# A change to a kernel

A Trainium2 kernel in raw Bass. Each change is traced through the code before it is run; then its result is given, and at the end why.

## The inputs

The reference program's inputs, by name, type and shape:

~~~text
x: float32 [16, 112, 256]
ctx_1024: float32 [16, 375, 256]
L0_xattn_Wq: float32 [256, 256]
L0_xattn_bq: float32 [256]
L0_xattn_Wk: float32 [256, 256]
L0_xattn_bk: float32 [256]
L0_xattn_Wv: float32 [256, 256]
L0_xattn_bv: float32 [256]
L0_ffn_w_router: float32 [256, 8]
L0_ffn_w_gating: float32 [256, 8]
L0_ffn_w_gate: float32 [8, 256, 1024]
L0_ffn_w_up: float32 [8, 256, 1024]
L0_ffn_w_down: float32 [8, 1024, 256]
~~~

## The kernel

This version passes the check below. Parts that the changes do not touch are left out, as marked.

~~~python
import concourse.bass as bass
from concourse import mybir
from contextlib import ExitStack
def xattn_ffn_kernel(nc, x, ctx, wq, bq, wk, bk, wv, bv, w_router, w_gating, w_gate, w_up, w_down, out):
    fp32, fp32r = mybir.dt.float32, mybir.dt.float32r
    ALU, ACT, AX = mybir.AluOpType, mybir.ActivationFunctionType, mybir.AxisListType
    B, TQ, D = x.shape
    TK = ctx.shape[1]
    E, _, F = w_gate.shape
    P = 128
    DK = D // P
    KT = 3
    KP = TK // KT
    SK = TK + TK % 2
    PAIRS = B // 2
    TP = 2 * TQ
    T = B * TQ
    CH = 4
    TC = T // CH
    BC = B // CH
    HALVES = 2
    FH = F // HALVES
    FT = FH // P
    STEPS = HALVES * CH * FT
    LAG = 2
    HS = 4
    EARLY = 2 * FT
    SCALE = float(D) ** -0.5
    EPS = 1e-5
    TEMP = 0.1
    DMA = 16
# ... lines 32 to 37 left out
    cw_dram = nc.dram_tensor("cw_dram", (E, T), fp32).ap()
    es = ExitStack()
    with es:
        def sb(name, shape, dt=fp32):
            return es.enter_context(nc.sbuf_tensor(name, shape, dt))
        def sem(name):
            return es.enter_context(nc.semaphore(name))
        def at_least(engine, semaphore, count):
            if not isinstance(count, int) or count > 0:
                engine.wait_ge(semaphore, count)
        ident = sb("ident", [P, P])
# ... lines 49 to 91 left out
        mv2 = sb("mv2", [TQ, 2, 2])
# ... lines 93 to 132 left out
        ps = es.enter_context(nc.psum_tensor("ps", [P, 8, 512], fp32))
# ... lines 134 to 152 left out
        ps_y = [ps[0:TQ, 4 + 2 * i:6 + 2 * i, :] for i in range(2)]
        x_parts = [sem(f"x_part{i}") for i in range(4)]
        weights_in, biases_in, router_in = [sem("wq_in"), sem("wk_in")], sem("biases_in"), sem("router_in")
        wv_in, bv_in = sem("wv_in"), sem("bv_in")
# ... lines 157 to 169 left out
        stats1_done, xn_done = sem("stats1_done"), sem("xn_done")
        stats2_done, xn2_done = sem("stats2_done"), sem("xn2_done")
        top_done, top_all_done, neg_top_done, mass_inverted = sem("top_done"), sem("top_all_done"), sem("neg_top_done"), sem("mass_inverted")
        x1_done, logits_done = sem("x1_done"), sem("logits_done")
        norm_step, bias1_done, bias2_done = sem("norm_step"), sem("bias1_done"), sem("bias2_done")
# ... lines 175 to 184 left out
        def inside(p):
            return not isinstance(p, int) or 0 <= p < PAIRS
        def three(w_high, w_low, m_high, m_low):
            return [(w_high, m_high), (w_high, m_low), (w_low, m_high)]
        def accumulate(dst, passes, first=True, last=True):
            for i, (w, m) in enumerate(passes):
                ins = nc.tensor.matmul(dst, w, m, start=first and i == 0, stop=last and i == len(passes) - 1)
            return ins
        def low(dst, src, high):
            return nc.vector.tensor_tensor(dst, src, high.bitcast(fp32), ALU.subtract)
        def half_weights(parts, half):
            gate = parts[:, half, 0, :].rearrange("p (k f) -> p k f", k=DK)
            up = parts[:, half, 1, :].rearrange("p (k f) -> p k f", k=DK)
            down = parts[:, half, 2, :].rearrange("p (t d) -> p t d", t=FT)
            return gate, up, down
        pieces = [(i, slice(j * 512, (j + 1) * 512)) for i in range(3) for j in range(DK * FH // 512)]
        block = es.enter_context(nc.Block())
        @block.sync
        def _(sp):
            for i, src in enumerate((wq, wk)):
                sp.dma_start(wqk_raw[i], src.rearrange("(k p) n -> p k n", p=P)).then_inc(weights_in[i], DMA)
            sp.dma_start(xs[:, 0:2, :], x_v[:, 0:2, :]).then_inc(x_parts[0], DMA)
            with nc.allow_non_contiguous_dma("a few short rows"):
                for i, src in enumerate((bq, bk)):
                    sp.dma_start(b_raw[:, i, :], src.rearrange("(k p) -> p k", p=P)).then_inc(biases_in, DMA)
            sp.dma_start(ctx_raw, ctx_v[0]).then_inc(ctx_in, DMA)
            sp.dma_start(xs[:, 2:4, :], x_v[:, 2:4, :]).then_inc(x_parts[1], DMA)
            sp.dma_start(bv_all, bv[None, :].broadcast_to((TQ, D))).then_inc(bv_in, DMA)
            sp.dma_start(wv_raw, wv.rearrange("(k p) n -> p k n", p=P)).then_inc(wv_in, DMA)
            with nc.allow_non_contiguous_dma("a few short rows"):
                for i, src in enumerate((w_router, w_gating)):
                    sp.dma_start(wr_raw[:, :, i * E:(i + 1) * E], src.rearrange("(k p) n -> p k n", p=P)).then_inc(router_in, DMA)
            sp.dma_start(xs[:, 4:8, :], x_v[:, 4:8, :]).then_inc(x_parts[2], DMA)
            def load_ctx(p):
                sp.wait_ge(ct_ready, 2 * p)
                sp.dma_start(ctx_raw, ctx_v[p]).then_inc(ctx_in, DMA)
            def load_nat(p):
                sp.wait_ge(cn_lo_done, 2 * p)
                sp.dma_start(ctx_nat[:], ctx_v[p]).then_inc(nat_in, DMA)
            def keep_input(p):
                sp.wait_ge(st_hi_done, p + 1)
                sp.wait_ge(st_lo_done, p + 1)
                sp.dma_start(h_in_hi[:, :, bass.ds(p * TP, TP)].bitcast(fp32), st_hi[:, :, :].bitcast(fp32)).then_inc(h_in_done, DMA)
                sp.dma_start(h_in_lo[:, :, bass.ds(p * TP, TP)].bitcast(fp32), st_lo[:, :, :].bitcast(fp32)).then_inc(h_in_done, DMA)
            def load_weights(e, half):
                at_least(sp, w_done, 2 * e + half)
                for i, v in enumerate((gate_v, up_v)):
                    sp.dma_start(w_raw[:, i, :].rearrange("p (k f) -> p k f", k=DK), v[e, half]).then_inc(w_in, DMA)
                sp.dma_start(w_raw[:, 2, :].rearrange("p (t d) -> p t d", t=FT), down_v[e, half]).then_inc(w_in, DMA)
            def load_cw(e, c):
                sp.dma_start(cw_all[:, c * TC:(c + 1) * TC],
                             cw_dram[e, c * TC:(c + 1) * TC][None, :].broadcast_to((P, TC))).then_inc(cw_in[c], DMA)
            sp.dma_start(ctx_nat[:], ctx_v[0]).then_inc(nat_in, DMA)
            sp.dma_start(xs[:, 8:B, :], x_v[:, 8:B, :]).then_inc(x_parts[3], DMA)
            load_ctx(1)
            load_weights(0, 0)
# ... lines 241 to 256 left out
                load_cw(0, c)
            with sp.Fori(0, E - 1) as e:
                load_weights(e + 1, 0)
                load_weights(e + 1, 1)
                for c in range(CH):
                    sp.wait_ge(part_done, 2 * CH * e + CH + c + 1)
                    load_cw(e + 1, c)
            for c in range(CH):
                sp.wait_ge(y_done, c + 1)
                sp.dma_start(out_v[:, c * BC:(c + 1) * BC, :], xs[:, c * BC:(c + 1) * BC, :]).then_inc(stored, DMA)
            sp.wait_ge(stored, DMA * CH)
        @block.gpsimd
        def _(pool):
            nc.gpsimd.memset(ident[:], 0.0).then_inc(zeros_set, 1)
            nc.gpsimd.memset(eps_c[:], EPS)
            nc.gpsimd.memset(power_c[:], -0.5)
            nc.gpsimd.memset(zero_c[:], 0.0)
            nc.gpsimd.memset(ones[:], 1.0)
            if SK > TK:
                for t in (ct_hi, ct_lo):
                    nc.gpsimd.memset(t[:, :, :, TK:SK].bitcast(fp32), 0.0)
            pool.wait_ge(zeros_set, 1)
            nc.gpsimd.affine_select(out=ident[:], in_=ident[:], compare_op=ALU.not_equal, fill=1.0, base=0,
                                    pattern=[[-1, P]], channel_multiplier=1).then_inc(consts_set, 1)
            pool.wait_ge(consts_set, 1)
            def norm_terms(mv, var, root, shift, bias, n, steps, done):
                nc.gpsimd.tensor_tensor(var, mv[:, :, 1], eps_c[:, 0:n], ALU.add).then_inc(norm_step, 1)
                pool.wait_ge(norm_step, steps + 1)
                nc.gpsimd.tensor_tensor(root, var, power_c[:, 0:n], ALU.pow).then_inc(norm_step, 1)
                pool.wait_ge(norm_step, steps + 2)
                nc.gpsimd.tensor_tensor(shift, mv[:, :, 0], root, ALU.mult).then_inc(norm_step, 1)
                pool.wait_ge(norm_step, steps + 3)
                nc.gpsimd.tensor_tensor(bias, zero_c[:, 0:n], shift, ALU.subtract).then_inc(done, 1)
            def norm2_terms(p, steps):
                pool.wait_ge(stats2_done, p + 1)
                norm_terms(mv2[:], var2[:], rstd2[:], shift2[:], bias2[:], 2, steps, bias2_done)
            def low_ctx(p):
                for b in range(2):
                    pool.wait_ge(cn_hi_done, 2 * p + b + 1)
                    nc.gpsimd.tensor_tensor(cn_lo[:, bass.ds(p % 2, 1), b, :, :], ctx_nat[:, b, :].rearrange("p (s t d) -> p s t d", s=1, t=KT),
                                            cn_hi[:, bass.ds(p % 2, 1), b, :, :].bitcast(fp32), ALU.subtract).then_inc(cn_lo_done, 1)
            def add_bv(p):
                pool.wait_ge(xn_done, p + 1)
                for b in range(2):
                    rows = xs[:, bass.ds(2 * p + b, 1), :]
                    ins = nc.gpsimd.tensor_tensor(rows, rows, bv_all[:, None, :], ALU.add)
                ins.then_inc(bv_added, 1)
            def low_weights(e, half, some=pieces):
                n = 2 * e + half
                pool.wait_ge(w_hi_done if some[-1] == pieces[-1] else w_hi_begun, n + 1)
                for i, s in some:
                    ins = nc.gpsimd.tensor_tensor(w_lo[:, half, i, s], w_raw[:, i, s], w_hi[:, half, i, s].bitcast(fp32), ALU.subtract)
                if some[-1] == pieces[-1]:
                    ins.then_inc(w_done, 1)
            def pair(p):
                if inside(p - 2):
                    norm2_terms(p - 2, 3 * (p + 2))
                if inside(p + 1):
                    add_bv(p + 1)
                if inside(p):
                    low_ctx(p)
            def norm1_terms(i, rows, stats):
                pool.wait_ge(stats1_done, stats)
                norm_terms(mv1[:, rows], var1[:, rows], rstd1[:, rows], shift1[:, rows], bias1[:, rows],
                           rows.stop - rows.start, 3 * i, bias1_done)
            norm1_terms(0, slice(0, 2), 1)
            norm1_terms(1, slice(2, 4), 2)
            norm1_terms(2, slice(4, 8), 4)
            pool.wait_ge(bv_in, DMA)
            add_bv(0)
            pair(0)
            low_weights(0, 0, pieces[:3])
            pair(1)
            norm1_terms(3, slice(8, B), 6)
            low_weights(0, 0, pieces[3:])
            norm2_terms(0, 12)
            add_bv(3)
            low_ctx(2)
            with pool.Fori(3, PAIRS - 2) as p:
                pair(p)
            for p in range(PAIRS - 2, PAIRS + 2):
                pair(p)
            def add_part(k, c):
                pool.wait_ge(part_done, k + 1)
                at_least(pool, acc_done, k - 2 * CH + 1)
                a = acc[:, :, c * TC:(c + 1) * TC]
                nc.gpsimd.tensor_tensor(a, a, part[:, c % 2, :, :], ALU.add).then_inc(acc_done, 1)
            def expert(e, first=False, last=False):
                if not first:
                    add_part(2 * CH * e - 1, CH - 1)
                low_weights(e, 1)
                if not first:
                    for c in range(CH):
                        add_part(2 * CH * e + c, c)
                if not last:
                    low_weights(e + 1, 0)
                for c in range(CH - 1):
                    add_part(2 * CH * e + CH + c, c)
            expert(0, first=True)
            with pool.Fori(1, E - 1) as e:
                expert(e)
            expert(E - 1, last=True)
        @block.scalar
        def _(sc):
            def norm1(p):
                for b in range(2):
                    i = bass.ds(2 * p + b, 1)
                    ins = nc.scalar.activation(xn[:, b, :], xs[:, i, :], ACT.Identity, bias=bias1[:, i], scale=rstd1[:, i])
                ins.then_inc(xn_done, 1)
            def norm2(p):
                sc.wait_ge(bias2_done, p + 1)
                for b in range(2):
                    ins = nc.scalar.activation(xn2[:, b, :], xs[:, bass.ds(2 * p + b, 1), :], ACT.Identity,
                                               bias=bias2[:, b:b + 1], scale=rstd2[:, b:b + 1])
                ins.then_inc(xn2_done, 1)
            def xt_high(p):
                sc.wait_ge(xt_ready, p + 1)
                nc.scalar.copy(xt_hi[:], ps_x).then_inc(xt_hi_done, 1)
            def ct_high(p, b):
                sc.wait_ge(ct_ready, 2 * p + b + 1)
                nc.scalar.copy(ct_hi[:, b, :, 0:TK], ps_c).then_inc(ct_hi_done, 1)
            def q_high(p):
                sc.wait_ge(q_ready, p + 1)
                for j in range(DK):
                    ins = nc.scalar.activation(q_hi[:, j, :], ps_x[:, j, :], ACT.Identity, bias=qbias[:, j:j + 1])
                ins.then_inc(q_hi_done, 1)
            def exponentials(p):
                sc.wait_ge(neg_top_done, p + 1)
                for b in range(2):
                    nc.scalar.activation(probs[:, b, :], ps_s[b][:, 0:TK], ACT.Exp, bias=neg_top[:, b:b + 1],
                                         accum_out=mass[:, b:b + 1]).then_inc(probs_done, 1)
            def pt_high(p, b):
                sc.wait_ge(pt_ready, 2 * p + b + 1)
                nc.scalar.copy(pt_hi[:, b, :, :], ps_p[b]).then_inc(pt_hi_done, 1)
            def normalise(p):
                sc.wait_ge(mix_ready, p + 1)
                sc.wait_ge(mass_inverted, p + 1)
                for b in range(2):
                    ins = nc.scalar.activation(mix[:, b, :], ps_a[:, b, :], ACT.Identity, scale=inv_mass[:, b:b + 1])
                ins.then_inc(mix_done, 1)
            def at_high(p):
                sc.wait_ge(at_ready, p + 1)
                nc.scalar.copy(at_hi[:], ps_at).then_inc(at_hi_done, 1)
            def st_high(p):
                sc.wait_ge(x2t_ready, p + 1)
                at_least(sc, h_in_done, 2 * DMA * p)
                nc.scalar.copy(st_hi[:], ps_x2).then_inc(st_hi_done, 1)
            def cn_high(p):
                sc.wait_ge(nat_in, DMA * (p + 1))
                at_least(sc, mix_ready, p - 1)
                for b in range(2):
                    nc.scalar.copy(cn_hi[:, bass.ds(p % 2, 1), b, :, :],
                                   ctx_nat[:, b, :].rearrange("p (s t d) -> p s t d", s=1, t=KT)).then_inc(cn_hi_done, 1)
            def high_weights(e, half, some=pieces):
                n = 2 * e + half
                sc.wait_ge(w_in, 3 * DMA * (n + 1))
                at_least(sc, down_ready, CH * (n - 1))
                for i, s in some:
                    ins = nc.scalar.copy(w_hi[:, half, i, s], w_raw[:, i, s])
                ins.then_inc(w_hi_done if some[-1] == pieces[-1] else w_hi_begun, 1)
            def activate(e, s):
                n = STEPS * e + s
                sc.wait_ge(gate_ready, n + 1)
                at_least(sc, hid_done, n - 1)
                nc.scalar.activation(act[:, s % 2, :], ps_g[s % 2], ACT.Silu).then_inc(act_done, 1)
                sc.wait_ge(hid_done, n + 1)
                nc.scalar.copy(hs[:, 0, s % HS, :], hid[:, s % 2, :]).then_inc(hid_hi_done, 1)
            for i, hi in enumerate((wqt_hi, wkt_hi)):
                sc.wait_ge(wt_ready, i + 1)
                nc.scalar.copy(hi, ps_wt[i]).then_inc(wt_hi_done, 1)
            sc.wait_ge(bias1_done, 1)
            norm1(0)
            sc.wait_ge(m_ready, 1)
            nc.scalar.mul(m_hi[:], ps_m, SCALE).then_inc(m_hi_done, 1)
            xt_high(0)
            ct_high(0, 0)
            sc.wait_ge(vb_done, 1)
            q_high(0)
            sc.wait_ge(bias1_done, 2)
            sc.wait_ge(q_bk_done, 1)
            norm1(1)
            ct_high(0, 1)
            sc.wait_ge(wv_in, DMA)
            nc.scalar.copy(wv_hi[:], wv_raw).then_inc(wv_hi_done, 1)
            sc.wait_ge(router_in, 2 * DMA)
            nc.scalar.copy(wr_hi[:], wr_raw[:]).then_inc(wv_hi_done, 1)
            def pair(p):
                if inside(p - 1):
                    pt_high(p - 1, 0)
                    pt_high(p - 1, 1)
                if inside(p + 1):
                    xt_high(p + 1)
                if inside(p):
                    cn_high(p)
                if inside(p + 1):
                    ct_high(p + 1, 0)
                if inside(p - 2):
                    norm2(p - 2)
                if inside(p):
                    exponentials(p)
                if inside(p - 1):
                    normalise(p - 1)
                if inside(p + 1):
                    ct_high(p + 1, 1)
                if inside(p - 1):
                    at_high(p - 1)
                if inside(p - 1) and not inside(p - 2):
                    high_weights(0, 0, pieces[3:])
                if inside(p - 2):
                    st_high(p - 2)
                if not inside(p + 1):
                    activate(0, 0)
                if inside(p + 1):
                    q_high(p + 1)
                if not inside(p + 1):
                    activate(0, 1)
                if inside(p + 2):
                    sc.wait_ge(bias1_done, 4 if inside(p - 2) else 3)
                    sc.wait_ge(q_bk_done, p + 2)
                    norm1(p + 2)
            pair(0)
            high_weights(0, 0, pieces[:3])
            pair(1)
            with sc.Fori(2, PAIRS - 2) as p:
                pair(p)
            for p in range(PAIRS - 2, PAIRS):
                pair(p)
            last_pair = PAIRS - 1
            pt_high(last_pair, 0)
            pt_high(last_pair, 1)
            activate(0, 2)
            normalise(last_pair)
            at_high(last_pair)
            activate(0, 3)
            norm2(last_pair - 1)
            st_high(last_pair - 1)
            activate(0, 4)
            norm2(last_pair)
            st_high(last_pair)
            activate(0, 5)
            sc.wait_ge(cw_step, 2)
            lgv = lg[:, :, :].rearrange("p (b two) e -> p b two e", two=2)
            nc.scalar.activation(lgv[:, :, 0, :], lgv[:, :, 0, :], ACT.Exp)
            nc.scalar.activation(lgv[:, :, 1, :], lgv[:, :, 1, :], ACT.Exp, scale=1.0 / TEMP).then_inc(lg_exp, 1)
            activate(0, 6)
            activate(0, 7)
            def expert(e, first=False, last=False):
                for s in range(EARLY if first else 0, STEPS):
                    if s == (EARLY if first else LAG):
                        high_weights(e, 1)
                    if s == STEPS // 2 + LAG and not last:
                        high_weights(e + 1, 0)
                    activate(e, s)
            expert(0, first=True)
            with sc.Fori(1, E - 1) as e:
                expert(e)
            expert(E - 1, last=True)
        @block.vector
        def _(ve):
            def stats1(first, end):
                for b in range(first, end):
                    nc.vector.bn_stats(bn1[:, b, :], xs[:, b, :])
                nc.vector.drain()
                for b in range(first, end):
                    ins = nc.vector.bn_aggr(mv1[:, b, :], bn1[:, b, :])
                ins.then_inc(stats1_done, 1)
            def xt_low(p):
                ve.wait_ge(xt_hi_done, p + 1)
                low(xt_lo[:], ps_x, xt_hi[:]).then_inc(xt_lo_done, 1)
            def ct_low(p, b):
                ve.wait_ge(ct_hi_done, 2 * p + b + 1)
                low(ct_lo[:, b, :, 0:TK], ps_c, ct_hi[:, b, :, 0:TK]).then_inc(ct_lo_done, 1)
            def q_low(p):
                ve.wait_ge(q_hi_done, p + 1)
                for j in range(DK):
                    ins = nc.vector.scalar_tensor_tensor(q_lo[:, j, :], ps_x[:, j, :], qbias[:, j:j + 1],
                                                         q_hi[:, j, :].bitcast(fp32), ALU.add, ALU.subtract)
                ins.then_inc(q_lo_done, 1)
            def times_bk(p):
                nc.vector.drain()
                for b in range(2):
                    ins = nc.vector.tensor_tensor_reduce(q_prod[:, b, :], xn[:, b, :], v_row[:], 1.0, 0.0, ALU.mult, ALU.add,
                                                         accum_out=q_bk[:, b:b + 1])
                ins.then_inc(q_bk_done, 1)
            def maxima(p):
                for b in range(2):
                    ve.wait_ge(scores_ready, 2 * p + b + 1)
                    ins = nc.vector.tensor_reduce(top[:, b:b + 1], ps_s[b][:, 0:TK], AX.X, ALU.max)
                ins.then_inc(top_done, 1)
                ve.wait_ge(q_bk_done, p + 1)
                ve.wait_ge(top_done, p + 1)
                nc.vector.scalar_tensor_tensor(top_all[:], q_bk[:], c0[:, 0:1], top[:], ALU.add, ALU.add).then_inc(top_all_done, 1)
                ve.wait_ge(top_all_done, p + 1)
                nc.vector.scalar_tensor_tensor(neg_top[:], q_bk[:], c0[:, 0:1], top_all[:], ALU.add, ALU.subtract).then_inc(neg_top_done, 1)
            def pt_low(p, b):
                ve.wait_ge(pt_hi_done, 2 * p + b + 1)
                low(pt_lo[:, b, :, :], ps_p[b], pt_hi[:, b, :, :]).then_inc(pt_lo_done, 1)
            def invert_mass(p):
                ve.wait_ge(probs_done, 2 * p + 2)
                nc.vector.reciprocal(inv_mass[:], mass[:]).then_inc(mass_inverted, 1)
            def at_low(p):
                ve.wait_ge(at_hi_done, p + 1)
                low(at_lo[:], ps_at, at_hi[:]).then_inc(at_lo_done, 1)
            def st_low(p):
                ve.wait_ge(st_hi_done, p + 1)
                low(st_lo[:], ps_x2, st_hi[:]).then_inc(st_lo_done, 1)
            def residual1(p):
                ve.wait_ge(o_ready, p + 1)
                ve.wait_ge(bv_added, p + 1)
                rows = xs[:, bass.ds(2 * p, 2), :]
                nc.vector.tensor_tensor(rows, rows, ps_o, ALU.add).then_inc(x1_done, 1)
            def stats2(p):
                nc.vector.drain()
                for b in range(2):
                    ins = nc.vector.bn_stats(bn2[:, b, :], xs[:, bass.ds(2 * p + b, 1), :])
                nc.vector.drain()
                for b in range(2):
                    ins = nc.vector.bn_aggr(mv2[:, b, :], bn2[:, b, :])
                ins.then_inc(stats2_done, 1)
            def keep_logits(p):
                ve.wait_ge(logits_ready, p + 1)
                nc.vector.tensor_copy(logits[:, bass.ds(2 * p, 2), :], ps_l).then_inc(logits_done, 1)
            def hidden(e, s):
                n = STEPS * e + s
                ve.wait_ge(act_done, n + 1)
                ve.wait_ge(up_ready, n + 1)
                at_least(ve, hid_hi_done, n - 1)
                nc.vector.tensor_tensor(hid[:, s % 2, :], act[:, s % 2, :], ps_u[s % 2], ALU.mult).then_inc(hid_done, 1)
                ve.wait_ge(hid_hi_done, n + 1)
                low(hs[:, 1, s % HS, :], hid[:, s % 2, :], hs[:, 0, s % HS, :]).then_inc(hid_lo_done, 1)
            nc.vector.memset(lg_f, 0.0).then_inc(lg_cleared, 1)
            ve.wait_ge(x_parts[0], DMA)
            stats1(0, 2)
            ve.wait_ge(biases_in, 2 * DMA)
            nc.vector.tensor_copy(b_split[:, :, :, 0], b_raw[:])
            nc.vector.tensor_tensor(bqk_prod[:], b_raw[:, 0, :], b_raw[:, 1, :], ALU.mult).then_inc(b_hi_done, 1)
            ve.wait_ge(b_hi_done, 1)
            low(b_split[:, :, :, 1], b_raw[:], b_split[:, :, :, 0]).then_inc(b_hi_done, 1)
            for i, (hi, lo) in enumerate(((wqt_hi, wqt_lo), (wkt_hi, wkt_lo))):
                ve.wait_ge(wt_hi_done, i + 1)
                low(lo, ps_wt[i], hi).then_inc(wt_lo_done, 1)
            ve.wait_ge(b_hi_done, 2)
            nc.vector.tensor_copy(bk_cols[:, :, :, :], b_split[:, 1, :, :, None].bitcast(fp32).broadcast_to((P, DK, 2, TQ))).then_inc(b_split_done, 1)
            ve.wait_ge(x_parts[1], DMA)
            stats1(2, 4)
            ve.wait_ge(m_hi_done, 1)
            nc.vector.scalar_tensor_tensor(m_lo[:], ps_m, SCALE, m_hi[:].bitcast(fp32), ALU.mult, ALU.subtract).then_inc(m_lo_done, 1)
            xt_low(0)
            ct_low(0, 0)
            ve.wait_ge(vb_ready, 1)
            nc.vector.tensor_reduce(vb_sum[:], ps_b, AX.X, ALU.add).then_inc(vb_summed, 1)
            nc.vector.tensor_scalar(v_row[:], ps_v, SCALE, None, ALU.mult).then_inc(vb_summed, 1)
            nc.vector.tensor_scalar(c0[:], ps_c0, SCALE, None, ALU.mult)
            ve.wait_ge(vb_summed, 2)
            nc.vector.tensor_scalar(qbias[:], vb_sum[:], SCALE, None, ALU.mult).then_inc(vb_done, 1)
            times_bk(0)
            ve.wait_ge(x_parts[2], DMA)
            stats1(4, 6)
            q_low(0)
            stats1(6, 8)
            ct_low(0, 1)
            def pair(p):
                if inside(p - 1):
                    invert_mass(p - 1)
                    pt_low(p - 1, 0)
                    pt_low(p - 1, 1)
                if inside(p + 1):
                    xt_low(p + 1)
                if inside(p):
                    maxima(p)
                if inside(p + 1):
                    ct_low(p + 1, 0)
                    times_bk(p + 1)
                if not inside(p - 1):
                    ve.wait_ge(x_parts[3], DMA)
                    stats1(8, 12)
                elif not inside(p - 2):
                    stats1(12, B)
                if inside(p - 1):
                    at_low(p - 1)
                if inside(p + 1):
                    ct_low(p + 1, 1)
                if inside(p - 2):
                    st_low(p - 2)
                if not inside(p + 1):
                    hidden(0, 0)
                if inside(p + 1):
                    q_low(p + 1)
                if not inside(p + 1):
                    hidden(0, 1)
                if inside(p - 1):
                    residual1(p - 1)
                if inside(p - 1) and inside(p + 1):
                    stats2(p - 1)
                if inside(p - 2):
                    keep_logits(p - 2)
            pair(0)
            ve.wait_ge(wv_hi_done, 2)
            low(wv_lo[:], wv_raw, wv_hi[:]).then_inc(wv_lo_done, 1)
            low(wr_lo[:], wr_raw[:], wr_hi[:]).then_inc(wv_lo_done, 1)
            pair(1)
            with ve.Fori(2, PAIRS - 2) as p:
                pair(p)
            for p in range(PAIRS - 2, PAIRS):
                pair(p)
            last_pair = PAIRS - 1
            invert_mass(last_pair)
            pt_low(last_pair, 0)
            pt_low(last_pair, 1)
            hidden(0, 2)
            stats2(last_pair - 1)
            at_low(last_pair)
            hidden(0, 3)
            residual1(last_pair)
            st_low(last_pair - 1)
            stats2(last_pair)
            hidden(0, 4)
            keep_logits(last_pair - 1)
            st_low(last_pair)
            hidden(0, 5)
            keep_logits(last_pair)
            lv = logits[:, :, :].rearrange("p b (two e) -> p (b two) e", two=2)
            ve.wait_ge(logits_done, PAIRS)
            nc.vector.tensor_reduce(lg_top[:], lv, AX.X, ALU.max).then_inc(cw_step, 1)
            ve.wait_ge(cw_step, 1)
            nc.vector.tensor_tensor(lg[:], lv, lg_top[:, :, None].broadcast_to((TQ, 2 * B, E)), ALU.subtract).then_inc(cw_step, 1)
            ve.wait_ge(lg_exp, 1)
            nc.vector.tensor_reduce(lg_sum[:], lg[:], AX.X, ALU.add).then_inc(cw_step, 1)
            ve.wait_ge(cw_step, 3)
            nc.vector.reciprocal(lg_top[:], lg_sum[:]).then_inc(cw_step, 1)
            ve.wait_ge(cw_step, 4)
            nc.vector.tensor_tensor(lg[:], lg[:], lg_top[:, :, None].broadcast_to((TQ, 2 * B, E)), ALU.mult).then_inc(cw_step, 1)
            ve.wait_ge(cw_step, 5)
            lgv = lg[:, :, :].rearrange("p (b two) e -> p b two e", two=2)
            nc.vector.tensor_tensor(cw[:], lgv[:, :, 0, :], lgv[:, :, 1, :], ALU.mult).then_inc(cw_step, 1)
            ve.wait_ge(cw_step, 6)
            nc.vector.tensor_reduce(cw_sum[:], cw[:], AX.X, ALU.add).then_inc(cw_step, 1)
            ve.wait_ge(cw_step, 7)
            nc.vector.tensor_scalar(cw_sum[:], cw_sum[:], 1e-9, None, ALU.add).then_inc(cw_step, 1)
            ve.wait_ge(cw_step, 8)
            nc.vector.reciprocal(lg_sum[:, 0:B], cw_sum[:]).then_inc(cw_step, 1)
            ve.wait_ge(cw_step, 9)
            nc.vector.tensor_tensor(cw_t[:, :, :].rearrange("p e b -> p b e"), cw[:],
                                    lg_sum[:, 0:B, None].broadcast_to((TQ, B, E)), ALU.mult).then_inc(cw_ready, 1)
            ve.wait_ge(cw_rows_ready, 1)
            nc.vector.tensor_copy(cw_rows[:], ps_cw).then_inc(cw_rows_done, 1)
            hidden(0, 6)
            hidden(0, 7)
            def expert(e, first=False, last=False):
                for s in range(EARLY if first else 0, STEPS + (LAG if last else 0)):
                    if s < STEPS:
                        hidden(e, s)
                    turn = 2 * FT if first and s == 2 * FT else s - 1 if s % FT == 1 and not (first and s in (1, FT + 1)) else None
                    if turn is not None:
                        i = 0 if s == 2 * FT else turn // FT - 1
                        k, c = 2 * CH * e + i, i % CH
                        ve.wait_ge(down_ready, k + 1)
                        ve.wait_ge(cw_in[c], DMA * ((e if i >= 0 else e - 1) + 1))
                        fresh = first and 0 <= i < CH
                        if not fresh:
                            at_least(ve, acc_done, k - 2 - CH + 1)
                        dst = acc[:, :, c * TC:(c + 1) * TC] if fresh else part[:, c % 2, :, :]
                        nc.vector.tensor_tensor(dst, ps_d[c % 2], cw_all[:, None, c * TC:(c + 1) * TC].broadcast_to((P, DK, TC)),
                                                ALU.mult).then_inc(part_done, 1)
                        if last and i == 2 * CH - 1:
                            ve.wait_ge(part_done, k + 1)
                            ve.wait_ge(acc_done, k - 2 * CH + 1)
                            a = acc[:, :, c * TC:(c + 1) * TC]
                            nc.vector.tensor_tensor(a, a, part[:, c % 2, :, :], ALU.add).then_inc(acc_done, 1)
                    if last and s >= STEPS // 2 + 2 * FT and s % FT == 0:
                        residual2((s - STEPS // 2) // FT - 2)
            def residual2(c):
                ve.wait_ge(y_ready, c + 1)
                rows = xs[:, c * BC:(c + 1) * BC, :].rearrange("p (k b) d -> p k (b d)", k=DK)
                nc.vector.tensor_tensor(rows, rows, ps_y[c % 2], ALU.add).then_inc(y_done, 1)
            expert(0, first=True)
            with ve.Fori(1, E - 1) as e:
                expert(e)
            expert(E - 1, last=True)
            residual2(CH - 1)
        @block.tensor
        def _(pe):
            def transpose_norm(p):
                pe.wait_ge(xn_done, p + 1)
                at_least(pe, q_lo_done, p)
                for b in range(2):
                    for k in range(DK):
                        ins = nc.tensor.transpose(ps_x[:, k, b * TQ:(b + 1) * TQ], xn[:, b, k * P:(k + 1) * P], ident[0:TQ, 0:TQ])
                ins.then_inc(xt_ready, 1)
            def transpose_ctx(p, b):
                pe.wait_ge(ctx_in, DMA * (p + 1))
                at_least(pe, ct_lo_done, 2 * p + b)
                for k in range(DK):
                    for t in range(KT):
                        at = t * D + k * P
                        ins = nc.tensor.transpose(ps_c[:, k, t * KP:(t + 1) * KP], ctx_raw[:, b, at:at + P], ident[0:KP, 0:KP])
                ins.then_inc(ct_ready, 1)
            def queries(p):
                pe.wait_ge(xt_lo_done, p + 1)
                for j in range(DK):
                    cols = slice(j * P, (j + 1) * P)
                    ins = accumulate(ps_x[:, j, :], [t for k in range(DK) for t in
                                                     three(m_hi[:, k, cols], m_lo[:, k, cols], xt_hi[:, k, :], xt_lo[:, k, :])])
                ins.then_inc(q_ready, 1)
            def scores(p, b):
                if b == 0:
                    pe.wait_ge(q_lo_done, p + 1)
                pe.wait_ge(ct_lo_done, 2 * p + b + 1)
                rows = slice(b * TQ, (b + 1) * TQ)
                accumulate(ps_s[b], [t for k in range(DK) for t in
                                     three(q_hi[:, k, rows], q_lo[:, k, rows], ct_hi[:, b, k, :], ct_lo[:, b, k, :])]).then_inc(scores_ready, 1)
            def transpose_probs(p, b):
                pe.wait_ge(probs_done, 2 * p + b + 1)
                if b == 1:
                    at_least(pe, x1_done, p)
                for t in range(KT):
                    ins = nc.tensor.transpose(ps_p[b][:, t, :], probs[:, b, t * KP:(t + 1) * KP], ident[0:TQ, 0:TQ])
                ins.then_inc(pt_ready, 1)
            def mix_ctx(p):
                pe.wait_ge(pt_lo_done, 2 * p + 2)
                pe.wait_ge(cn_lo_done, 2 * p + 2)
                for b in range(2):
                    ins = accumulate(ps_a[:, b, :], [x for t in range(KT) for x in
                                                     three(pt_hi[:, b, t, :], pt_lo[:, b, t, :], cn_hi[:, p % 2, b, t, :], cn_lo[:, p % 2, b, t, :])])
                ins.then_inc(mix_ready, 1)
            def transpose_mix(p):
                pe.wait_ge(mix_done, p + 1)
                for b in range(2):
                    for k in range(DK):
                        ins = nc.tensor.transpose(ps_at[:, k, b * TQ:(b + 1) * TQ], mix[:, b, k * P:(k + 1) * P], ident[0:TQ, 0:TQ])
                ins.then_inc(at_ready, 1)
            def values(p):
                pe.wait_ge(at_lo_done, p + 1)
                for b in range(2):
                    rows = slice(b * TQ, (b + 1) * TQ)
                    ins = accumulate(ps_o[:, b, :], [t for k in range(DK) for t in
                                                     three(at_hi[:, k, rows], at_lo[:, k, rows], wv_hi[:, k, :], wv_lo[:, k, :])])
                ins.then_inc(o_ready, 1)
            def transpose_norm2(p):
                pe.wait_ge(xn2_done, p + 1)
                at_least(pe, logits_done, p)
                for b in range(2):
                    for k in range(DK):
                        ins = nc.tensor.transpose(ps_x2[:, k, b * TQ:(b + 1) * TQ], xn2[:, b, k * P:(k + 1) * P], ident[0:TQ, 0:TQ])
                ins.then_inc(x2t_ready, 1)
            def route(p):
                pe.wait_ge(st_lo_done, p + 1)
                for b in range(2):
                    rows = slice(b * TQ, (b + 1) * TQ)
                    ins = accumulate(ps_l[:, b, :], [t for k in range(DK) for t in
                                                     three(st_hi[:, k, rows], st_lo[:, k, rows], wr_hi[:, k, :], wr_lo[:, k, :])])
                ins.then_inc(logits_ready, 1)
            def keep_busy(n):
                for _ in range(n):
                    nc.tensor.matmul(ps_idle, lg_f[:, 0:TQ], lg_f, start=True, stop=True)
# ... lines 812 to 839 left out
            def pair(p):
                if inside(p - 1):
                    transpose_probs(p - 1, 0)
                    transpose_probs(p - 1, 1)
                if not inside(p - 1):
                    scores(p, 0)
                if inside(p + 1):
                    transpose_norm(p + 1)
                if not inside(p - 1):
                    scores(p, 1)
                if inside(p - 1) and inside(p):
                    scores(p, 0)
                if inside(p + 1):
                    transpose_ctx(p + 1, 0)
                if inside(p - 1) and inside(p):
                    scores(p, 1)
                if inside(p - 1):
                    mix_ctx(p - 1)
                if not inside(p + 1):
                    gate_up(0, 0, first=True)
                if inside(p + 1):
                    transpose_ctx(p + 1, 1)
                if inside(p - 2):
                    transpose_norm2(p - 2)
                if inside(p - 1):
                    transpose_mix(p - 1)
                if inside(p + 1):
                    queries(p + 1)
                if not inside(p + 1):
                    pe.wait_ge(probs_done, 2 * PAIRS - 1)
                    gate_up(0, 1)
                if inside(p - 1):
                    if not inside(p - 2):
                        pe.wait_ge(wv_lo_done, 2)
                    values(p - 1)
                if inside(p - 2):
                    route(p - 2)
            def gate_up(e, s, first=False):
                n = STEPS * e + s
                half, c, f = s // (CH * FT), s // FT % CH, s % FT
                gate_hi, up_hi, _ = half_weights(w_hi, half)
                gate_lo, up_lo, _ = half_weights(w_lo, half)
                cols, toks = slice(f * P, (f + 1) * P), slice(c * TC, (c + 1) * TC)
                if s % (CH * FT) == 0:
                    pe.wait_ge(w_done, 2 * e + half + 1)
                if first and half == 0 and f == 0:
                    pe.wait_ge(h_in_done, 2 * DMA * PAIRS // CH * (c + 1))
                if first and s == EARLY:
                    pe.wait_ge(cw_rows_done, 1)
                at_least(pe, act_done, n - 1)
                accumulate(ps_g[s % 2], [t for k in range(DK) for t in
                                         three(gate_hi[:, k, cols], gate_lo[:, k, cols], h_in_hi[:, k, toks], h_in_lo[:, k, toks])]
                           ).then_inc(gate_ready, 1)
                at_least(pe, hid_done, n - 1)
                accumulate(ps_u[s % 2], [t for k in range(DK) for t in
                                         three(up_hi[:, k, cols], up_lo[:, k, cols], h_in_hi[:, k, toks], h_in_lo[:, k, toks])]
                           ).then_inc(up_ready, 1)
            def down(e, i, last=False):
                half, c, f, slot = i // (CH * FT) % HALVES, i // FT % CH, i % FT, i % HS
                _, _, down_hi = half_weights(w_hi, half)
                _, _, down_lo = half_weights(w_lo, half)
                pe.wait_ge(hid_lo_done, STEPS * e + i + 1)
                if f == 0:
                    at_least(pe, part_done, 2 * CH * e + i // FT - 1)
                    if last and half == HALVES - 1 and c >= 2:
                        pe.wait_ge(y_done, c - 1)
                for d in range(DK):
                    cols = slice(d * P, (d + 1) * P)
                    ins = accumulate(ps_d[c % 2][:, d, :],
                                     three(down_hi[:, f, cols], down_lo[:, f, cols], hs[:, 0, slot, :], hs[:, 1, slot, :]),
                                     first=f == 0, last=f == FT - 1)
                if f == FT - 1:
                    ins.then_inc(down_ready, 1)
            def sum_rows(c):
                pe.wait_ge(acc_done, 2 * CH * E - 2 * CH + c + 1)
                for j in range(BC):
                    b, bank, at = c * BC + j, j * D // 512, j * D % 512
                    for d in range(DK):
                        ins = nc.tensor.transpose(ps_y[c % 2][:, bank, at + d * P:at + (d + 1) * P], acc[:, d, b * TQ:(b + 1) * TQ], ident[:])
                ins.then_inc(y_ready, 1)
            def expert(e, first=False, last=False):
                for s in range(EARLY if first else 0, STEPS + (LAG if last else 0)):
                    if s < STEPS:
                        gate_up(e, s, first)
                    down(e, s - LAG, last)
                    if last and s >= STEPS // 2 + 2 * FT and s % FT == 0:
                        sum_rows((s - STEPS // 2) // FT - 2)
            pair(0)
            pair(1)
            with pe.Fori(2, PAIRS - 2) as p:
                pair(p)
            for p in range(PAIRS - 2, PAIRS):
                pair(p)
            last_pair = PAIRS - 1
            transpose_probs(last_pair, 0)
            gate_up(0, 2)
            transpose_probs(last_pair, 1)
            pe.wait_ge(probs_done, 2 * PAIRS)
            pe.wait_ge(pt_lo_done, 2 * PAIRS - 1)
            down(0, 0)
            mix_ctx(last_pair)
            down(0, 1)
            transpose_mix(last_pair)
            gate_up(0, 3)
            values(last_pair)
            gate_up(0, 4, first=True)
            transpose_norm2(last_pair - 1)
            down(0, 2)
            route(last_pair - 1)
            down(0, 3)
            transpose_norm2(last_pair)
            gate_up(0, 5)
            route(last_pair)
            gate_up(0, 6)
            gate_up(0, 7)
            pe.wait_ge(logits_done, PAIRS)
            down(0, 4)
            pe.wait_ge(cw_ready, 1)
            pe.wait_ge(act_done, EARLY - 1)
            nc.tensor.transpose(ps_cw, cw_t[:, :, :].rearrange("p e b -> p (e b)"), ident[0:TQ, 0:TQ]).then_inc(cw_rows_ready, 1)
            down(0, 5)
            expert(0, first=True)
            with pe.Fori(1, E - 1) as e:
                expert(e)
            expert(E - 1, last=True)
            sum_rows(CH - 1)
_INS = ['x', 'ctx_1024', 'L0_xattn_Wq', 'L0_xattn_bq', 'L0_xattn_Wk', 'L0_xattn_bk', 'L0_xattn_Wv', 'L0_xattn_bv',
        'L0_ffn_w_router', 'L0_ffn_w_gating', 'L0_ffn_w_gate', 'L0_ffn_w_up', 'L0_ffn_w_down']
def kernel(**inputs):
    import numpy as _np
    import concourse.bacc as _bacc
    from concourse import mybir as _mybir
    from concourse.bass_utils import run_bass_kernel_spmd as _run
    nc = _bacc.Bacc("TRN2", target_bir_lowering=False, num_devices=1)
    arrays, args = {}, []
    for name in _INS:
        a = _np.ascontiguousarray(inputs[name])
        arrays[f"in_{name}"] = a
        args.append(nc.dram_tensor(f"in_{name}", a.shape, _mybir.dt.from_np(a.dtype), kind="ExternalInput").ap())
    shape = tuple(inputs['x'].shape)
    args.append(nc.dram_tensor("out_dram", shape, _mybir.dt.from_np(_np.dtype('float32')), kind="ExternalOutput").ap())
    xattn_ffn_kernel(nc, *args)
    return _run(nc, [arrays], core_ids=[0]).results[0]["out_dram"]
~~~

## The check

Each version is built for the chip and then run in the instruction-level simulator with its race detector on. The run must end, and the outputs must be finite and agree with the reference within bounds. A version can fail by a data race, a semaphore race, a deadlock, NaN or inf, wrong values, a read of memory that it has not written, or a refusal by the build. The simulator fills memory that was never written with NaN and refuses most reads of bytes that still belong to an earlier tile. The race detector takes semaphore waits and drains, with what follows from them, as order. Queue order serves between TensorE's matmuls and transposes, except in the row-tile case below; on another engine it does not order a compute instruction's write after an earlier compute instruction's read, whatever the distance. It also counts as data races, when nothing orders them, two engines on one PSUM bank and 32-partition quadrant, reads included; two matmuls from different row tiles of one tiling mode into one bank and quadrant; and two Pool instructions in which different Q7 cores both read or both write the same 16 partitions, the cores being counted from each operand's start partition. A wait on an engine's compute instruction covers its earlier compute instructions. Most reads of SBUF or PSUM bytes last written under another tensor's name are refused, padding included.

## Change 1, to the kernel above

~~~diff
--- before.py
+++ after.py
@@ -328,8 +328,8 @@
             low_weights(0, 0, pieces[:3])
             pair(1)
             norm1_terms(3, slice(8, B), 6)
+            norm2_terms(0, 12)
             low_weights(0, 0, pieces[3:])
-            norm2_terms(0, 12)
             add_bv(3)
             low_ctx(2)
             with pool.Fori(3, PAIRS - 2) as p:
@@ -446,10 +446,13 @@
                     pt_high(p - 1, 1)
                 if inside(p + 1):
                     xt_high(p + 1)
-                if inside(p):
+                second = isinstance(p, int) and p == 1
+                if inside(p) and not second:
                     cn_high(p)
                 if inside(p + 1):
                     ct_high(p + 1, 0)
+                if second:
+                    cn_high(p)
                 if inside(p - 2):
                     norm2(p - 2)
                 if inside(p):
@@ -489,8 +492,8 @@
             at_high(last_pair)
             activate(0, 3)
             norm2(last_pair - 1)
+            activate(0, 4)
             st_high(last_pair - 1)
-            activate(0, 4)
             norm2(last_pair)
             st_high(last_pair)
             activate(0, 5)
@@ -627,10 +630,7 @@
                 if inside(p + 1):
                     ct_low(p + 1, 0)
                     times_bk(p + 1)
-                if not inside(p - 1):
-                    ve.wait_ge(x_parts[3], DMA)
-                    stats1(8, 12)
-                elif not inside(p - 2):
+                if inside(p - 1) and not inside(p - 2):
                     stats1(12, B)
                 if inside(p - 1):
                     at_low(p - 1)
@@ -651,6 +651,8 @@
                 if inside(p - 2):
                     keep_logits(p - 2)
             pair(0)
+            ve.wait_ge(x_parts[3], DMA)
+            stats1(8, 12)
             ve.wait_ge(wv_hi_done, 2)
             low(wv_lo[:], wv_raw, wv_hi[:]).then_inc(wv_lo_done, 1)
             low(wr_lo[:], wr_raw[:], wr_hi[:]).then_inc(wv_lo_done, 1)
@@ -668,9 +670,9 @@
             at_low(last_pair)
             hidden(0, 3)
             residual1(last_pair)
-            st_low(last_pair - 1)
             stats2(last_pair)
             hidden(0, 4)
+            st_low(last_pair - 1)
             keep_logits(last_pair - 1)
             st_low(last_pair)
             hidden(0, 5)
@@ -945,8 +947,8 @@
             gate_up(0, 4, first=True)
             transpose_norm2(last_pair - 1)
             down(0, 2)
+            down(0, 3)
             route(last_pair - 1)
-            down(0, 3)
             transpose_norm2(last_pair)
             gate_up(0, 5)
             route(last_pair)
~~~

### Trace

1. The hunks in order:
   - Pool: `norm2_terms(0, 12)` moves ahead of `low_weights(0, 0, pieces[3:])` (mv2, var2, rstd2, norm_step, bias2_done, w_lo, w_done).
   - ACT pair(1): `cn_high(1)` moves behind `ct_high(2, 0)` (cn_hi, ctx_nat, ct_hi, ps_c).
   - ACT tail: `activate(0, 4)` moves ahead of `st_high(last_pair - 1)` (act, hs, st_hi, ps_x2).
   - DVE: `stats1(8, 12)` with its x_parts[3] wait moves from inside pair(0) to after it (bn1, mv1, stats1_done).
   - DVE tail: `st_low(last_pair - 1)` moves from before `stats2(last_pair)` to after `hidden(0, 4)` (st_lo, bn2, mv2).
   - PE tail: `down(0, 3)` moves ahead of `route(last_pair - 1)` (ps_d, ps_l, down_ready).

2. Pool hunk. The norm_step counts stay right: norm1_terms(3) takes 9 to 12, norm2_terms(0, 12) takes 12 to 15, and pair(3) continues with `3 * (p + 2)` = 15 for pair 1. Can the earlier wait on stats2_done 1 block its own producer? stats2(0) follows residual1(0), which needs o_ready 1, values(0), at_low(0) and cn_lo_done 2. The last comes from low_ctx(0) in Pool pair(0), already issued. Nothing in that chain needs w_done. The SP lines that place load_weights(0, 1) are left out. However, w_done 1 needs ACT pair(1) up to `high_weights(0, 0, pieces[3:])`, behind both ct_high(2) calls, so SP already had to supply their loads before it. No cycle appears.

3. ACT pair(1). `second` holds only for the Python integer 1; the Fori variable gives False, and each p still gets one cn_high. Does ct_high(2, 0) need cn_high(1)? It waits for ct_ready 5, thus transpose_ctx(2, 0), ctx_in 48 and ct_lo_done 4. `load_ctx(2)` waits for ct_ready 4, from PE pair(0). None involves cn_hi_done 3 or 4. The left-out SP order could matter only if load_nat(2) stood before load_ctx(2), which the printed lines do not show. Consumers of cn_hi still wait through cn_hi_done and cn_lo_done.

4. DVE stats1. The order of the six stats1_done increments is kept: 0-2, 2-4, 4-6, 6-8, 8-12, 12-B. Pool waits for 6 and ACT pair(2) for bias1_done 4. `stats1(12, B)` runs only for p = 1. The drain leaving pair(0) is not needed for q_bk or top_all: times_bk(1) has its own drain after maxima(0).

5. Tail progress. activate(0, 4) on ACT waits for hid_done 5, now from a DVE `hidden(0, 4)` that stands before st_low(last-1). Ahead of it are residual1(last), which needs values(last), and stats2(last). On PE, values(last) and gate_up(0, 4) precede transpose_norm2(last-1). So hidden(0, 4) can run, then st_high(last-1) and st_low(last-1), then route(last-1). down(0, 3) needs hid_lo_done 4 from hidden(0, 3), earlier on DVE. No deadlock. The hs slot 0 overwrite by activate(0, 4) follows down(0, 0), covered by gate_ready 5.

6. What did the moved st_low(last-1) order? `mv2 = sb("mv2", [TQ, 2, 2])` is one buffer with no slot per pair. `stats2(last_pair)` writes it by bn_aggr; Pool's `norm2_terms(last-1)` reads mv2[:, :, 1] and mv2[:, :, 0]. Before, st_low(last-1) waited for st_hi_done = last, so for st_high(last-1), behind ACT `norm2(last-1)` with `sc.wait_ge(bias2_done, p + 1)`. That covered the Pool reads. In the loop the same chain holds: st_low(p-2) stands before stats2(p-1).

7. Does another wait replace it? Before stats2(last), DVE now has stats2(last-1), at_low(last), hidden(0, 3) and residual1(last).
   - hidden(0, 3) waits for act_done 4 and hid_hi_done 4; ACT's activate(0, 3) stands before norm2(last-1).
   - residual1(last) waits for bv_added PAIRS, from Pool pair(last-1), while norm2_terms(last-1) is in Pool pair(last+1).
   - o_ready PAIRS comes from values(last), ahead of transpose_norm2(last-1) on PE; its furthest Pool dependence is low_ctx(last) in Pool pair(last), again earlier.
   
   The drains inside stats2 order DVE only. The Trainium skill states that engines run independently and synchronise only by semaphores. The suspicion stands: the write of mv2 for the last pair is unordered with Pool's reads for the pair before.

8. The PE hunk closes down(0, 3)'s accumulation before route(last-1); it adds no ordering gap in the printed lines.

9. Ranking: the mv2 write-after-read between DVE and Pool is missing an edge on every schedule, so the race detector should report it even where timing happens to keep the values right. Overwritten statistics would be a consequence. No deadlock or build refusal was found ahead of it. The forecast is a data race.

Verdict before the run: it fails with a data race (chance of passing: 5 in 100).

### Result

The version failed with a data race.

~~~text
RaceCondition: Single-core race (core 0)
WRITE(mv2) without proper synchronization with prior op READ(mv2) which is Pool instruction #92, but this WRITE is only synchronized with Pool instructions through #91.
Prior Instruction I-420 :  PL TensorTensor wait:S[stats2_done]>=7 out=[dt.float32@var2_set:[[2, 112], [1, 2]]] in=[dt.float32@mv2_set+1:[[4, 112], [2, 2]], dt.float32@eps_c_set:[[16, 112], [1, 2]]] op=AluOpType.add  update:S[norm_step]++1
Current Instruction I-1819 : DVE BNStatsAggregate out=[dt.float32@mv2_set:[[4, 112], [1, 2]]] in=[dt.float32@bn2_set:[[12, 112], [1, 6]]] 
~~~

## Trying a fix

Step 6 found this fault: the wait for stats2_done at 7 marks Pool #92 as `norm2_terms(last_pair - 1)`, and I-1819 is the mv2 write of `stats2(last_pair)`. A repair can wait for xn2_done at last_pair: bias2_done alone would leave ACT's bias2 and rstd2 reads uncovered.

~~~diff
--- before.py
+++ after.py
@@ -671,4 +671,5 @@
             hidden(0, 3)
             residual1(last_pair)
+            ve.wait_ge(xn2_done, last_pair)
             stats2(last_pair)
             hidden(0, 4)
~~~

ACT signals xn2_done 7 after waiting for bias2_done 7, so the wait covers Pool's mv2 reads. It also covers ACT's reads of bias2 and rstd2 before stats2_done 8 lets Pool rewrite them. `norm2(last_pair - 1)` needs only stats2(6) and hidden(0, 3), both earlier on DVE, so no cycle appears. The remaining risk is a PSUM bank shared by tail tiles whose placement is left out, as hidden(0, 4) may now overlap transpose_norm2(6); that seems unlikely. Chance of passing: 88 in 100.

The patched version passed the check.

The run confirms the edge through xn2_done; the patched version was not run on a chip. The patch cures the fault and gives up the overlap of `stats2(7)` with `norm2(6)`. The forecast's "needs only stats2(6) and hidden(0, 3)" is false: `norm2(6)` also stands behind `normalise(7)`, which needs `invert_mass(7)`, likewise earlier on DVE. A second `mv2` slot would be another place, with a Pool wait protecting bias2 and rstd2; that was not run.

## Why change 1 failed

The deciding rule is in the check: only waits and drains, with what follows from them, order engines. Before the change, `st_low(6)` ahead of `stats2(7)` protected both Pool's reads of `mv2` and ACT's reads of `bias2` and `rstd2`. The Trainium skill ("Trainium Architecture — The Big Picture") also calls unsynchronised concurrent access to the same memory a real hazard. A chip could take the last pair's variance or mean for the pair before; whether timing would hide it is not run.

The trace in hindsight. Steps 6 and 7 decided it: one found the edge that the moved line carried, the other went through the remaining DVE waits and found none that covers the read. Both hold on recount.

Steps 2 and 3 leaned in part on left-out SP lines. The patched version keeps every move of change 1, so its pass settles that doubt for the check.

The trace named no second fault. It looked at `mv2` alone, though the same chain also kept ACT's reads of `bias2` and `rstd2` ahead of Pool's next writes. A wait for bias2_done on DVE would have ordered the first and not the second.

To carry over. When a step is moved past the next write of a buffer with one slot, list what its wait implied for other engines' reads of that buffer and of the buffers computed from it, and find another wait that still covers the last such read.
